# A change to a kernel

A Trainium2 kernel in raw Bass. Each change is traced through the code before it is run; then its result is given, and at the end why.

## The inputs

From the reference program:

~~~python
kernel_name = 'mk_gnn_preln_d1_gnn_r32_8086b9'
_drawn_inputs = setup_inputs
def setup_inputs(seed: int=0):
    np.random.seed(seed)
    _w = jnp.asarray
    def _rec_inputs():
        import jax
        import jax.numpy as jnp
        _gk = jax.random.key(seed)
        x = -0.000202 + 1 * jax.random.normal(jax.random.fold_in(_gk, 1), (50000, 128), jnp.float32)
        src = jax.random.randint(jax.random.fold_in(_gk, 2), (50000,), 0, 50000, jnp.int32)
        dst = jax.random.randint(jax.random.fold_in(_gk, 3), (50000,), 0, 50000, jnp.int32)
        _o = jnp.argsort(dst, stable=True)
        src = src[_o]
        dst = dst[_o]
        edge_attr_64 = 0.000155561 + 1.00019 * jax.random.normal(jax.random.fold_in(_gk, 11), (50000, 64), jnp.float32)
        return (x, src, dst, edge_attr_64)
    x, src, dst, edge_attr_64 = _rec_inputs()
    def _L0_gnn_setup():
        import jax, jax.numpy as jnp
        import numpy as np
        N_NODES, N_EDGES = (50000, 18750)
        NODE_DIM, EDGE_DIM = (128, 64)
        H, HD = (4, 32)
        key = jax.random.key(seed)
        k = jax.random.split(key, 6)
        node_features = jax.random.normal(k[0], (N_NODES, NODE_DIM), jnp.float32)
        edge_indices = jax.random.randint(k[1], (2, N_EDGES), 0, N_NODES, jnp.int32)
        edge_features = jax.random.normal(k[2], (N_EDGES, EDGE_DIM), jnp.float32)
        W_node = jax.random.normal(k[3], (H * HD, NODE_DIM), jnp.float32) / np.sqrt(NODE_DIM).astype(np.float32)
        W_edge = jax.random.normal(k[4], (H * HD, EDGE_DIM), jnp.float32) / np.sqrt(EDGE_DIM).astype(np.float32)
        a = jax.random.normal(k[5], (H, 3 * HD), jnp.float32)
        return {'node_features': node_features, 'edge_indices': edge_indices, 'edge_features': edge_features, 'W_node': W_node, 'W_edge': W_edge, 'a': a}
    _L0_gnn_all = _L0_gnn_setup()
    _L0_gnn_in = {k: v for k, v in _L0_gnn_all.items() if k in ('W_node', 'W_edge', 'a')}
    del _L0_gnn_all
    return {'x': x, 'src': src, 'dst': dst, 'edge_attr_64': edge_attr_64, 'L0_gnn_W_node': _L0_gnn_in['W_node'], 'L0_gnn_W_edge': _L0_gnn_in['W_edge'], 'L0_gnn_a': _L0_gnn_in['a']}
def setup_inputs(seed=0):
    import zlib
    import numpy as np
    out = dict(_drawn_inputs(seed))
    spreads = {}
    factors = {}
    for name, (base, spread) in spreads.items():
        noise = np.random.default_rng([zlib.crc32(name.encode()), seed]).standard_normal(out[name].shape)
        drawn = base * np.exp(spread * noise) if base else spread * noise
        out[name] = jnp.asarray(drawn.astype(out[name].dtype))
    for name, factor in factors.items():
        out[name] = (out[name] * factor).astype(out[name].dtype)
    return out
~~~

## The kernel

This version passes the check below. Parts that the changes do not touch are left out, as marked.

~~~python
import itertools
import concourse.bass as bass
from concourse import mybir
from contextlib import ExitStack
LOOP = 15
class Step:
    def __init__(self, turn, at):
        self.turn, self.at = turn, at
    def __add__(self, n):
        return Step(self.turn, self.at + n)
    def value(self, scale=1, plus=0):
        const = scale * self.at + plus
        return const if self.turn is None else self.turn * (LOOP * scale) + const
    def turns(self, ring, scale=1, plus=0):
        const = scale * (self.at // ring) + plus
        return const if self.turn is None else self.turn * (LOOP // ring * scale) + const
def general_path(nc, x, src, dst, edge, out, flag, w_h, w_tgt, w_edge, ident, ones, ring, banks):
    f32, i32 = mybir.dt.float32, mybir.dt.int32
    ALU, ACT, AX = mybir.AluOpType, mybir.ActivationFunctionType, mybir.AxisListType
    N, D = x.shape
    E, K = edge.shape
    H = w_tgt.shape[1]
    HD = D // H
    HC = D + H
    EPS = 1e-5
    NEWTON = 3
    GT = 125
    TILES = E // GT
    assert TILES * GT == E and N == E
    node_table = nc.dram_tensor("node_table_scratch", (N, HC + H), f32, kind="Internal").ap()
    max_table = nc.dram_tensor("max_table_scratch", (N, H), f32, kind="Internal").ap()
    sum_table = nc.dram_tensor("sum_table_scratch", (N, H + 1), f32, kind="Internal").ap()
    edge_scratch = nc.dram_tensor("edge_scratch", (E, K), f32, kind="Internal").ap()
    ctx = ExitStack()
    with ctx:
        used = 0
        def tile(width):
            nonlocal used
            used += width
            return ring[0:GT, used - width:used]
        def sem(name):
            return ctx.enter_context(nc.semaphore(name))
        rows, centred, squares, relu, relu_T = tile(D), tile(D), tile(D), tile(D), ring[0:D, 4 * D:4 * D + GT]
        used += D
        total, mean, square_sum, variance, rstd, root = (tile(1) for _ in range(6))
# ... lines 46 to 51 left out
        z_a, z_b, att, positive, tile_max, old_max, new_max = (tile(H) for _ in range(7))
# ... lines 53 to 71 left out
        def applies(engine):
            return engine.If(engine.value_load(flag[0:1, 0:1], min_val=0, max_val=1) < 1)
# ... lines 74 to 88 left out
                def load_ids(t, loaded):
                    here = bass.ds(t * GT, GT)
                    sp.dma_start(src_id, src[here].unsqueeze(1)).then_inc(loaded, 16)
                    sp.dma_start(dst_id, dst[here].unsqueeze(1)).then_inc(loaded, 16)
                    sp.dma_start(dst_ids, dst[here].unsqueeze(0).broadcast_to([GT, GT])).then_inc(loaded, 16)
                    return here
# ... lines 95 to 117 left out
            def gather(tile, table, ids, gathered):
                gp.indirect_dma_start(out=tile, out_offset=None, in_=table,
                                      in_offset=bass.IndirectOffsetOnAxis(ap=ids, axis=0)).then_inc(gathered, 16)
            def scatter(table, tile, ids, written):
                gp.indirect_dma_start(out=table, out_offset=bass.IndirectOffsetOnAxis(ap=ids, axis=0), in_=tile,
                                      in_offset=None).then_inc(written, 16)
# ... lines 124 to 153 left out
            def same_destination(t, steps, k):
                nc.vector.tensor_copy(dst_f, dst_id).then_inc(steps, 1)
                nc.vector.tensor_copy(dst_fs, dst_ids).then_inc(steps, 1)
                dve.wait_ge(steps, k(2))
                nc.vector.tensor_scalar(equal, dst_fs, dst_f, None, ALU.is_equal).then_inc(steps, 1)
# ... lines 159 to 254 left out
        def _(act):
            with applies(act):
                with act.Fori(0, TILES) as t:
                    act.wait_ge(b_diff, t + 1)
                    nc.scalar.activation(ex[:, 0:H], diff, ACT.Exp).then_inc(b_exp, 1)
                with act.Fori(0, TILES) as t:
                    act.wait_ge(c_gathered, t * (4 * 16) + 4 * 16)
                    nc.scalar.activation(em, dst_max, ACT.Exp, scale=-1.0).then_inc(c_exp, 1)
# ... lines 263 to 284 left out
def gat_layer(nc, x, src, dst, edge, w_node, w_edge, att, out):
    f32, i32, bf16 = mybir.dt.float32, mybir.dt.int32, mybir.dt.bfloat16
    ALU, ACT, AX = mybir.AluOpType, mybir.ActivationFunctionType, mybir.AxisListType
    N, D = x.shape
    E, K = edge.shape
    H = att.shape[0]
    HD = D // H
    EPS = 1e-5
    NEWTON = 3
    P = 128
    NT = 100
    UNITS = N // NT
    GU = 4
    STEPS = UNITS // GU
    GB = 5
    BU = GU * GB
    BATCHES = STEPS // GB
    UH = BU * H
    LONG = 3 * GB
    BR = LONG // GB
    SHORT = 3
    TURNED, MULTIPLIED, WEIGHED, SUMMED = 1, 2, 2 * GB + 1, 2 * GB + 2
    HC = D + H
    UC, UP = 4, UNITS // 4
    BL = 125
    NB = E // BL
    BP, BC = 100, NB // 100
    assert UNITS * NT == N and STEPS * GU == UNITS and BATCHES * GB == STEPS and NB * BL == E
    assert UC * UP == UNITS and BP * BC == NB and 2 * K == P and D == P and N == E
    start_scratch = nc.dram_tensor("window_start_scratch", (UNITS,), i32, kind="Internal").ap()
    flag_scratch = nc.dram_tensor("same_as_before_scratch", (UNITS, H, P + 1), f32, kind="Internal").ap()
    rel_scratch = nc.dram_tensor("relative_node_scratch", (UNITS * P,), bf16, kind="Internal").ap()
    ctx = ExitStack()
    with ctx:
        def sb(name, shape, dt=f32):
            return ctx.enter_context(nc.sbuf_tensor(name, shape, dt))
        def pb(name, shape, dt=f32):
            return ctx.enter_context(nc.psum_tensor(name, shape, dt))
        def sem(name):
            return ctx.enter_context(nc.semaphore(name))
        ident = sb("ident", [P, P])
        node_iota = sb("node_iota", [P, NT])
# ... lines 327 to 334 left out
        w_h = sb("w_h", [D, HC])
        w_tgt = sb("w_tgt", [D, H])
        w_edge2 = sb("w_edge2", [P, 2, H])
        dst_a = sb("dst_a", [BP, BC * BL], i32)
        pivot = sb("pivot", [BP, BC])
        below = sb("below", [UP, NB])
        block = sb("block", [UP, UC])
        block_i = sb("block_i", [UP, UC], i32)
        block_row = sb("block_row", [UP, UC, BL], i32)
        inblock = sb("inblock", [UP, UC])
        first = sb("first", [UP, UC])
        first_i = sb("first_i", [UP, UC], i32)
        dst_win = sb("dst_win", [UP, UC, P], i32)
        src_win = sb("src_win", [UP, UC, P], i32)
        src_winf = sb("src_winf", [UP, UC, P])
        dst_rel = sb("dst_rel", [UP, UC, P])
        same = sb("same", [UP, UC, P + 1])
        rel_bf = sb("rel_bf", [UP, UC, P], bf16)
        rel_col = sb("rel_col", [P, UNITS])
        src_col = sb("src_col", [P, UNITS], i32)
        starts = sb("starts", [1, UNITS], i32)
        idx = sb("idx", [P, BR, BU], i32)
        xs = sb("xs", [P, GB, GU, D])
        xn = sb("xn", [NT, BR, BU, D])
        hs = sb("hs", [P, BR, BU, HC])
        o = sb("o", [NT, GB, GU, D])
        mask = sb("mask", [P, BR, BU, NT])
        rel_row = sb("rel_row", [NT, GB, GU, P], bf16)
        maskT = sb("maskT", [NT, BR, BU, P], bf16)
        moments = sb("moments", [P, BR, BU, 2, 2, 3])
        wcol = sb("wcol", [P, BR, BU, H])
        rstd = sb("rstd", [P, BR, BU, 2])
        flags = sb("flags", [UH, BR, P + 1])
        early = hs[:, :, :, :].rearrange("p b u c -> p (b u c)")
        order = early[0:UP, 0:UC * (P - 1)].rearrange("p (c e) -> p c e", c=UC)
        inside = early[0:UP, UC * P:2 * UC * P]
        inversions = sb("inversions", [UP, 1])
        from_first = sb("from_first", [UP, 1])
        past_last = sb("past_last", [UP, 1])
# ... lines 374 to 390 left out
        z_src = sb("z_src", [P, BU, H])
        z_tgt = sb("z_tgt", [P, BU, H])
        z_a = sb("z_a", [P, BU, H])
        z_b = sb("z_b", [P, BU, H])
        z_l = sb("z_l", [P, BU, H])
# ... lines 396 to 415 left out
        p_out = pb("p_out", [P, GU, D])
        p_att = pb("p_att", [P, 512])
# ... lines 418 to 420 left out
        p_edge = p_att[:, 0:BR * UH].rearrange("p (b u h) -> p b u h", b=BR, u=BU)
        p_tgt = p_att[0:NT, BR * UH:(BR + 1) * UH].rearrange("p (u h) -> p u h", u=BU)
        p_z3 = p_z[:, 0:3 * UH].rearrange("p (u k h) -> p u k h", u=BU, k=3)
        pz_T = p_z[0:UH, 3 * UH:3 * UH + P]
# ... lines 425 to 446 left out
        h_done, h_sb, tgt_done, edge_done = sem("h_done"), sem("h_sb"), sem("tgt_done"), sem("edge_done")
        v_ready, sums_done, out_ready = sem("v_ready"), sem("sums_done"), sem("out_ready")
        gathers_begun = sem("gathers_begun")
        idx_ready, var4_ready, guess_ready, rstd_steps = sem("idx_ready"), sem("var4_ready"), sem("guess_ready"), sem("rstd_steps")
        tgt_steps, tgt3_ready, z3_done = sem("tgt_steps"), sem("tgt3_ready"), sem("z3_done")
        z_steps, z_ready, z_T, flag_steps = sem("z_steps"), sem("z_ready"), sem("z_T"), sem("flag_steps")
        max_steps, mseg_ready, diff_ready = sem("max_steps"), sem("mseg_ready"), sem("diff_ready")
        em_ready, ex_ready = sem("em_ready"), sem("ex_ready")
        sum_steps, wrow_ready, w_T, w_col = sem("sum_steps"), sem("wrow_ready"), sem("w_T"), sem("w_col")
        held_steps, held_ready, held_summed, holds_ready = (sem("held_steps"), sem("held_ready"), sem("held_summed"),
                                                            sem("holds_ready"))
        windows = ExitStack()
        windows_path = windows.enter_context(nc.Block())
        def pipeline(engine, step):
            head, last = SUMMED + LONG - 1, STEPS + SUMMED + 1
            turns = (STEPS - 1 - head) // LOOP
            for t in range(head):
                step(Step(None, t), t)
            with engine.Fori(0, turns) as turn:
                for t in range(head, head + LOOP):
                    step(Step(turn, t), t)
            for t in range(head + turns * LOOP, last):
                step(Step(None, t), t)
        def within(s, at_least=0):
            return s.turn is not None or at_least <= s.at < STEPS
        def wait(engine, semaphore, value):
            if not isinstance(value, int) or value > 0:
                engine.wait_ge(semaphore, value)
        def place(s):
            return (s.at // GB) % BR, slice(s.at % GB * GU, s.at % GB * GU + GU)
        @windows_path.sync
        def _(sp):
# ... lines 479 to 498 left out
            def load_nodes(s):
                b, us = place(s)
                wait(sp, sums_done, s.value(1, 1 - LONG))
                sp.dma_start(xn[:, b, us, :],
                             x[bass.ds(s.value(GU * NT), GU * NT), :].rearrange("(u n) d -> n u d", u=GU)
                             ).then_inc(node_loaded[s.at % LONG], 16)
            def load_edges(s):
                wait(sp, edge_T, s.value(1, 1 - GB))
                for u in range(GU):
                    start = sp.value_load(starts[0:1, bass.ds(s.value(GU, u), 1)], min_val=0, max_val=E - P)
                    sp.dma_start(ef[:, s.at % GB, u, :], edge[bass.ds(start, P), :]).then_inc(edge_loaded[s.at % GB], 16)
            def load_rows(s):
                wait(sp, maskT_ready, s.value(1, 1 - GB))
                sp.dma_start(rel_row[:, s.at % GB, :, :].rearrange("n u e -> n (u e)"),
                             rel_scratch[bass.ds(s.value(GU * P), GU * P)].unsqueeze(0).broadcast_to([NT, GU * P])
                             ).then_inc(rel_loaded[s.at % GB], 16)
            def load_flags(s):
                wait(sp, wrow_ready, s.turns(GB, 1, 1 - BR))
                sp.dma_start(flags[:, (s.at // GB) % BR, :],
                             flag_scratch[bass.ds(s.turns(GB, BU), BU), :, :].rearrange("u h e -> (u h) e")
                             ).then_inc(flags_loaded[(s.at // GB) % BR], 16)
            def step(t, at):
                for s in ([t, t + 1] if t.turn is None and at == 0 else []) + [t + 2]:
                    if within(s):
                        load_rows(s)
                        load_nodes(s)
                        load_edges(s)
                        if s.at % GB == 0:
                            load_flags(s)
                s = t + -SUMMED
                if within(s):
                    sp.wait_ge(out_ready, s.value(1, 1))
                    sp.dma_start(out[bass.ds(s.value(GU * NT), GU * NT), :].rearrange("(u n) d -> n u d", u=GU),
                                 o[:, s.at % GB, :, :]).then_inc(out_stored[s.at % GB], 16)
            pipeline(sp, step)
            for i in range(GB):
                sp.wait_ge(out_stored[i], 16 * len(range(i, STEPS, GB)))
        @windows_path.gpsimd
        def _(gp):
            nc.gpsimd.memset(ones[:, :], 1.0).then_inc(pool_const, 1)
            nc.gpsimd.iota(node_iota[:, :], pattern=[[1, NT]], base=0, channel_multiplier=0,
                           allow_small_or_imprecise_dtypes=True).then_inc(pool_const, 1)
            nc.gpsimd.iota(node_number[:, :], pattern=[[0, 1]], base=0, channel_multiplier=1,
                           allow_small_or_imprecise_dtypes=True).then_inc(pool_const, 1)
# ... lines 543 to 558 left out
            def gather(s):
                b, us = place(s)
                wait(gp, idx_ready, s.turns(GB, 1, 1))
                wait(gp, src_relu, s.value(1, 1 - GB))
                gp.sem_inc(gathers_begun, 1)
                for i, u in enumerate(range(us.start, us.stop)):
                    gp.indirect_dma_start(out=xs[:, s.at % GB, i, :], out_offset=None, in_=x,
                                          in_offset=bass.IndirectOffsetOnAxis(ap=idx[:, b, u:u + 1], axis=0)
                                          ).then_inc(src_gathered[s.at % GB], 16)
            def step(t, at):
                if t.turn is None and at == 0:
                    for k in range(3):
                        gather(t + k)
                if within(t + 3):
                    gather(t + 3)
            pipeline(gp, step)
        @windows_path.vector
        def _(dve):
# ... lines 577 to 643 left out
            def statistics(s, chain):
                b, us = place(s)
                dve.wait_ge(src_gathered[s.at % GB], s.turns(GB, 16 * GU, 16 * GU))
                flat = moments[:, b, :, :, :, :].rearrange("p u a c m -> p u a (c m)")
                for i, u in enumerate(range(us.start, us.stop)):
                    nc.vector.bn_stats(flat[:, u, 0, :], xs[:, s.at % GB, i, :]).then_inc(stats_raw, 1)
                    next(chain, None)
                dve.wait_ge(node_loaded[s.at % LONG], s.turns(LONG, 16, 16))
                for u in range(us.start, us.stop):
                    nc.vector.bn_stats(flat[0:NT, u, 1, :], xn[:, b, u, :]).then_inc(stats_raw, 1)
                    next(chain, None)
            def means(s):
                b, us = place(s)
                half = moments[:, b, us, :, :, :]
                wait(dve, node_relu, s.value(1, 1 - SHORT))
                dve.wait_ge(stats_raw, s.value(2 * GU, 2 * GU))
                nc.vector.scalar_tensor_tensor(negmean2[:, s.at % SHORT, :, :], half[:, :, :, 0, 1], -1.0, half[:, :, :, 1, 1],
                                               ALU.mult, ALU.subtract).then_inc(means_ready, 1)
            def masks(s, chain):
                b, us = place(s)
                wait(dve, sums_done, s.value(1, 1 - LONG))
                nc.vector.tensor_tensor(mask[:, b, us, :], node_iota[:, :].unsqueeze(1).broadcast_to([P, GU, NT]),
                                        rel_col[:, bass.ds(s.value(GU), GU)].unsqueeze(2).broadcast_to([P, GU, NT]),
                                        ALU.is_equal).then_inc(mask_ready, 1)
                next(chain, None)
                dve.wait_ge(rel_loaded[s.at % GB], s.turns(GB, 16, 16))
                wait(dve, z3_done, s.turns(GB, 1, 1 - BR))
                nc.vector.tensor_scalar(maskT[:, b, us, :], rel_row[:, s.at % GB, :, :], node_number[:, 0:1], None,
                                        ALU.is_equal).then_inc(maskT_ready, 1)
            def weigh(s):
                b, us = place(s)
                dve.wait_ge(w_col, s.turns(GB, 1, 1))
                wait(dve, sums_done, s.value(1, 1 - SHORT))
                nc.vector.tensor_tensor(v[:, s.at % SHORT, :, :].rearrange("p u (h j) -> p u h j", h=H),
                                        hs[:, b, us, 0:D].rearrange("p u (h j) -> p u h j", h=H),
                                        wcol[:, b, us, :].unsqueeze(3).broadcast_to([P, GU, H, HD]),
                                        ALU.mult).then_inc(v_ready, 1)
            def batch_of(s):
                return (s.at // GB) % BR, s.turns(GB)
            def variances(s):
                b, _ = batch_of(s)
                half = moments[:, b, :, :, :, :]
                k = lambda n: s.turns(GB, 4 + 3 * NEWTON, n)
                dve.wait_ge(means_ready, s.turns(GB, GB, GB))
                nc.vector.tensor_tensor(r4[:, :, :], half[:, :, :, 0, 1], half[:, :, :, 1, 1], ALU.subtract).then_inc(rstd_steps, 1)
                nc.vector.tensor_tensor(var4[:, :, :], half[:, :, :, 0, 2], half[:, :, :, 1, 2], ALU.add).then_inc(rstd_steps, 1)
                yield
                dve.wait_ge(rstd_steps, k(2))
                nc.vector.tensor_tensor(r4[:, :, :], r4[:, :, :], r4[:, :, :], ALU.mult).then_inc(rstd_steps, 1)
                nc.vector.tensor_scalar(var4[:, :, :], var4[:, :, :], 4.0 / D, 4.0 * EPS, ALU.mult, ALU.add).then_inc(rstd_steps, 1)
                yield
                dve.wait_ge(rstd_steps, k(4))
                nc.vector.tensor_tensor(var4[:, :, :], var4[:, :, :], r4[:, :, :], ALU.add).then_inc(var4_ready, 1)
                yield
                dve.wait_ge(var4_ready, s.turns(GB, 1, 1))
                nc.vector.tensor_scalar(rstd[:, b, :, :].bitcast(i32), var4[:, :, :].bitcast(i32), -0.5, float(0x5F3759DF),
                                        ALU.mult, ALU.add).then_inc(guess_ready, 1)
            def inverse_deviations(s):
                b, _ = batch_of(s)
                r = rstd[:, b, :, :]
                k = lambda n: s.turns(GB, 4 + 3 * NEWTON, n)
                dve.wait_ge(guess_ready, s.turns(GB, 1, 1))
                for i in range(NEWTON):
                    nc.vector.tensor_tensor(r4[:, :, :], r, r, ALU.mult).then_inc(rstd_steps, 1)
                    yield
                    dve.wait_ge(rstd_steps, k(5 + 3 * i))
                    nc.vector.scalar_tensor_tensor(r4[:, :, :], r4[:, :, :], -0.5, var4[:, :, :], ALU.mult, ALU.mult).then_inc(rstd_steps, 1)
                    yield
                    dve.wait_ge(rstd_steps, k(6 + 3 * i))
                    nc.vector.scalar_tensor_tensor(r, r4[:, :, :], 1.5, r, ALU.add, ALU.mult).then_inc(rstd_steps, 1)
                    yield
                    dve.wait_ge(rstd_steps, k(7 + 3 * i))
            def targets(s):
                b, _ = batch_of(s)
                dve.wait_ge(tgt_done, s.turns(GB, GB, GB))
                wait(dve, z3_done, s.turns(GB))
                k = lambda n: s.turns(GB, 5, n)
                nc.vector.tensor_tensor(tgt[:, :, :], p_tgt, rstd[0:NT, b, :, 1].unsqueeze(2).broadcast_to([NT, BU, H]),
                                        ALU.mult).then_inc(tgt_steps, 1)
                yield
                dve.wait_ge(tgt_steps, k(1))
                nc.vector.tensor_copy(tgt3[:, :, 0, :], tgt[:, :, :]).then_inc(tgt_steps, 1)
                yield
                dve.wait_ge(tgt_steps, k(2))
                nc.vector.tensor_tensor(tgt_rest[:, :, :], tgt[:, :, :], tgt3[:, :, 0, :], ALU.subtract).then_inc(tgt_steps, 1)
                yield
                dve.wait_ge(tgt_steps, k(3))
                nc.vector.tensor_copy(tgt3[:, :, 1, :], tgt_rest[:, :, :]).then_inc(tgt_steps, 1)
                yield
                dve.wait_ge(tgt_steps, k(4))
                nc.vector.tensor_tensor(tgt_rest2[:, :, :], tgt_rest[:, :, :], tgt3[:, :, 1, :], ALU.subtract).then_inc(tgt_steps, 1)
                yield
                dve.wait_ge(tgt_steps, k(5))
                nc.vector.tensor_copy(tgt3[:, :, 2, :], tgt_rest2[:, :, :]).then_inc(tgt3_ready, 1)
            def attention(s):
                b, _ = batch_of(s)
                k = lambda n: s.turns(GB, 4, n)
                dve.wait_ge(h_sb, s.turns(GB, GB, GB))
                nc.vector.tensor_tensor(z_src[:, :, :], hs[:, b, :, D:HC], rstd[:, b, :, 0].unsqueeze(2).broadcast_to([P, BU, H]),
                                        ALU.mult).then_inc(z_steps, 1)
                dve.wait_ge(edge_done, s.turns(GB, GB, GB))
                dve.wait_ge(z3_done, s.turns(GB, 1, 1))
                yield
                dve.wait_ge(z_steps, k(1))
                nc.vector.tensor_tensor(z_a[:, :, :], z_src[:, :, :], p_edge[:, b, :, :], ALU.add).then_inc(z_steps, 1)
                nc.vector.tensor_reduce(z_tgt[:, :, :], p_z3.rearrange("p u k h -> p u h k"), axis=AX.X, op=ALU.add).then_inc(z_steps, 1)
                yield
                dve.wait_ge(z_steps, k(3))
                nc.vector.tensor_tensor(z_b[:, :, :], z_a[:, :, :], z_tgt[:, :, :], ALU.add).then_inc(z_steps, 1)
                yield
                dve.wait_ge(z_steps, k(4))
                wait(dve, z_T, s.turns(GB))
                nc.vector.scalar_tensor_tensor(z_l[:, :, :], z_b[:, :, :], 0.2, z_b[:, :, :], ALU.mult, ALU.max).then_inc(z_ready, 1)
            def segments(s):
                b, _ = batch_of(s)
                dve.wait_ge(flags_loaded[b], s.turns(LONG, 16, 16))
                nc.vector.tensor_scalar(isend[:, :], flags[:, b, 1:P + 1], -1.0, 1.0, ALU.mult, ALU.add).then_inc(flag_steps, 1)
                nc.vector.tensor_tensor_scan(cfwd[:, :], flags[:, b, 0:P], ones[0:UH, :], 0.0, ALU.mult, ALU.add).then_inc(flag_steps, 1)
            def maxima(s):
                b, _ = batch_of(s)
                k = lambda n: s.turns(GB, 2, n)
                dve.wait_ge(z_T, s.turns(GB, 1, 1))
                nc.vector.tensor_tensor_scan(mfwd[:, :], flags[:, b, 0:P], pz_T, 0.0, ALU.mult, ALU.max).then_inc(max_steps, 1)
                yield
                dve.wait_ge(max_steps, k(1))
                dve.wait_ge(flag_steps, k(1))
                nc.vector.tensor_tensor(mend[:, :], mfwd[:, :], isend[:, :], ALU.mult).then_inc(max_steps, 1)
                yield
                dve.wait_ge(max_steps, k(2))
                wait(dve, em_ready, s.turns(GB))
                nc.vector.tensor_tensor_scan(mseg[:, ::-1], flags[:, b, 1:P + 1][:, ::-1], mend[:, ::-1], 0.0,
                                             ALU.mult, ALU.max).then_inc(mseg_ready, 1)
                yield
                dve.wait_ge(mseg_ready, s.turns(GB, 1, 1))
                wait(dve, ex_ready, s.turns(GB))
                nc.vector.tensor_tensor(diff[:, :], pz_T, mseg[:, :], ALU.subtract).then_inc(diff_ready, 1)
            def normalise(s):
                b, _ = batch_of(s)
                k = lambda n: s.turns(GB, 6, n)
                dve.wait_ge(ex_ready, s.turns(GB, 1, 1))
                nc.vector.tensor_tensor_scan(sfwd[:, :], flags[:, b, 0:P], ex[:, :], 0.0, ALU.mult, ALU.add).then_inc(sum_steps, 1)
                dve.wait_ge(em_ready, s.turns(GB, 1, 1))
                dve.wait_ge(flag_steps, s.turns(GB, 2, 2))
                nc.vector.scalar_tensor_tensor(rest[:, :], cfwd[:, :], float(E), em[:, :], ALU.subtract, ALU.mult).then_inc(sum_steps, 1)
                yield
                dve.wait_ge(sum_steps, k(2))
                nc.vector.tensor_tensor(den[:, :], sfwd[:, :], rest[:, :], ALU.subtract).then_inc(sum_steps, 1)
                yield
                dve.wait_ge(sum_steps, k(3))
                nc.vector.tensor_tensor(dend[:, :], den[:, :], isend[:, :], ALU.mult).then_inc(sum_steps, 1)
                yield
                dve.wait_ge(sum_steps, k(4))
                nc.vector.tensor_tensor_scan(dseg[:, ::-1], flags[:, b, 1:P + 1][:, ::-1], dend[:, ::-1], 0.0,
                                             ALU.mult, ALU.add).then_inc(sum_steps, 1)
                yield
                dve.wait_ge(sum_steps, k(5))
                nc.vector.reciprocal(rden[:, :], dseg[:, :]).then_inc(sum_steps, 1)
                yield
                dve.wait_ge(sum_steps, k(6))
                wait(dve, w_T, s.turns(GB))
                nc.vector.tensor_tensor(wrow[:, :], ex[:, :], rden[:, :], ALU.mult).then_inc(wrow_ready, 1)
            def weight_columns(s):
                b, _ = batch_of(s)
                dve.wait_ge(w_T, s.turns(GB, 1, 1))
                nc.vector.tensor_tensor(wcol[:, b, :, :], pw_c, rstd[:, b, :, 0].unsqueeze(2).broadcast_to([P, BU, H]),
                                        ALU.mult).then_inc(w_col, 1)
            def step(t, at):
                g = at % GB
                last_batch = t + -GB
                closing = at >= GB and within(last_batch + -g)
                ended = at >= 2 * GB and within(last_batch + -GB + -g)
                chain = iter(())
                if ended and g == 0:
                    chain = normalise(last_batch + -GB)
                if ended and g == 1:
                    weight_columns(last_batch + -GB)
                if closing and g == 1:
                    chain = inverse_deviations(last_batch)
                if closing and g == 3:
                    chain = attention(last_batch)
                if closing and g == 4:
                    chain = maxima(last_batch)
                if within(t):
                    statistics(t, chain)
                    means(t)
                    if g == 0 and at > 0 and within(t + GB):
                        nc.vector.tensor_copy(idx[:, (at // GB + 1) % BR, :],
                                              src_col[:, bass.ds(t.turns(GB, BU, BU), BU)]).then_inc(idx_ready, 1)
                    if g == GB - 1:
                        chain = itertools.chain(chain, variances(t))
                    if g == 1 and closing:
                        chain = itertools.chain(chain, targets(last_batch))
                    next(chain, None)
                    masks(t, chain)
                    next(chain, None)
                elif closing and g == 1:
                    chain = itertools.chain(chain, targets(last_batch))
                if closing and g == 2:
                    segments(last_batch)
                for _ in chain:
                    pass
                if within(t + -WEIGHED):
                    weigh(t + -WEIGHED)
            pipeline(dve, step)
        @windows_path.scalar
        def _(act):
            def relu_rows(s):
                b, us = place(s)
                act.wait_ge(means_ready, s.value(1, 1))
                wait(act, src_T, s.value(1, 1 - SHORT))
                for i, u in enumerate(range(us.start, us.stop)):
                    last = nc.scalar.activation(rs[:, s.at % SHORT, i, :], xs[:, s.at % GB, i, :], ACT.Relu, scale=2.0, bias=negmean2[:, s.at % SHORT, i, 0:1])
                last.then_inc(src_relu, 1)
                wait(act, node_T, s.value(1, 1 - SHORT))
                for i, u in enumerate(range(us.start, us.stop)):
                    last = nc.scalar.activation(rn[:, s.at % SHORT, i, :], xn[:, b, u, :], ACT.Relu, scale=2.0, bias=negmean2[0:NT, s.at % SHORT, i, 1:2])
                last.then_inc(node_relu, 1)
            def step(t, at):
                g = at % GB
                if at >= GB and within(t + -GB + -g) and g == 4:
                    act.wait_ge(mseg_ready, t.turns(GB))
                    wait(act, wrow_ready, t.turns(GB, 1, -1))
                    nc.scalar.activation(em[:, :], mseg[:, :], ACT.Exp, scale=-1.0).then_inc(em_ready, 1)
                    act.wait_ge(diff_ready, t.turns(GB))
                    nc.scalar.activation(ex[:, :], diff[:, :], ACT.Exp).then_inc(ex_ready, 1)
                if within(t):
                    relu_rows(t)
                s = t + -SUMMED
                if within(s):
                    act.wait_ge(sums_done, s.value(1, 1))
                    wait(act, out_stored[s.at % GB], s.turns(GB, 16))
                    nc.scalar.copy(o[:, s.at % GB, :, :], p_out[0:NT, :, :]).then_inc(out_ready, 1)
                s = t + -MULTIPLIED
                if within(s):
                    b, us = place(s)
                    act.wait_ge(h_done, s.value(1, 1))
                    wait(act, v_ready, s.value(1, 1 - LONG))
                    nc.scalar.copy(hs[:, b, us, :].rearrange("p (q u) c -> p q u c", q=2), ph).then_inc(h_sb, 1)
                s = t + -TURNED
                if within(s):
                    act.wait_ge(edge_T, s.value(1, 1))
                    wait(act, edge_done, s.value(1, 1 - SHORT))
                    nc.scalar.copy(efT[:, s.at % SHORT, :, :], pe_T).then_inc(edge_T_sb, 1)
                    act.wait_ge(src_T, s.value(1, 1))
                    wait(act, h_done, s.value(1, 1 - SHORT))
                    nc.scalar.copy(rsT[:, s.at % SHORT, :, :], p_src[:, :, :]).then_inc(src_T_sb, 1)
                    act.wait_ge(node_T, s.value(1, 1))
                    wait(act, tgt_done, s.value(1, 1 - SHORT))
                    nc.scalar.copy(rnT[:, s.at % SHORT, :, :], pn).then_inc(node_T_sb, 1)
            pipeline(act, step)
        @windows_path.tensor
        def _(pe):
# ... lines 896 to 913 left out
            for c in range(UC):
                last = nc.tensor.transpose(p_src[:, :, :].rearrange("p u e -> p (u e)")[:, c * UP:(c + 1) * UP],
                                           dst_rel[:, c, :], ident[0:UP, 0:UP])
            last.then_inc(rel_turned, 1)
            pe.wait_ge(held_ready, 1)
            nc.tensor.matmul(p_node[0:1, 0:1], held[:, :], ones[0:UP, 0:1], start=True, stop=True).then_inc(held_summed, 1)
            pe.wait_ge(w_ready, 4)
            pe.wait_ge(cols_ready, 2)
            pe.wait_ge(holds_ready, 1)
            def sums(s):
                b, us = place(s)
                wait(pe, out_ready, s.value())
                pe.wait_ge(node_loaded[s.at % LONG], s.turns(LONG, 16, 16))
                pe.wait_ge(v_ready, s.value(1, 1))
                for i, u in enumerate(range(us.start, us.stop)):
                    nc.tensor.matmul(p_out[0:NT, i, :], ident[0:NT, 0:NT], xn[:, b, u, :], start=True, stop=False)
                    last = nc.tensor.matmul(p_out[0:NT, i, :], mask[:, b, u, :], v[:, s.at % SHORT, i, :], start=False, stop=True)
                last.then_inc(sums_done, 1)
            def products(s):
                b, us = place(s)
                pe.wait_ge(src_T_sb, s.value(1, 1))
                wait(pe, h_sb, s.value())
                for i in range(GU):
                    last = nc.tensor.matmul(ph[:, i // 2, i % 2, :], rsT[:, s.at % SHORT, i, :], w_h[:, :], start=True, stop=True)
                last.then_inc(h_done, 1)
                pe.wait_ge(edge_T_sb, s.value(1, 1))
                wait(pe, tgt_steps, s.turns(GB, 5, -4))
                for q in range(2):
                    u = us.start + 2 * q
                    last = nc.tensor.matmul(p_edge[:, b, u:u + 2, :], efT[:, s.at % SHORT, q, :], w_edge2[:, :, :],
                                            start=True, stop=True)
                last.then_inc(edge_done, 1)
                pe.wait_ge(node_T_sb, s.value(1, 1))
                for i, u in enumerate(range(us.start, us.stop)):
                    last = nc.tensor.matmul(p_tgt[:, u, :], rnT[:, s.at % SHORT, i, :], w_tgt[:, :], start=True, stop=True)
                last.then_inc(tgt_done, 1)
            def transposes(s):
                b, us = place(s)
                pe.wait_ge(edge_loaded[s.at % GB], s.turns(GB, 16 * GU, 16 * GU))
                wait(pe, edge_T_sb, s.value())
                for q in range(2):
                    last = nc.tensor.transpose(pe_T[:, q, :], ef[:, s.at % GB, 2 * q:2 * q + 2, :].rearrange("p u k -> p (u k)"),
                                               ident[:, :])
                last.then_inc(edge_T, 1)
                pe.wait_ge(src_relu, s.value(1, 1))
                wait(pe, src_T_sb, s.value())
                for i in range(GU):
                    last = nc.tensor.transpose(p_src[:, i, :], rs[:, s.at % SHORT, i, :], ident[:, :])
                last.then_inc(src_T, 1)
                pe.wait_ge(node_relu, s.value(1, 1))
                wait(pe, node_T_sb, s.value())
                for i in range(GU):
                    last = nc.tensor.transpose(pn[:, i, :], rn[:, s.at % SHORT, i, :], ident[0:NT, 0:NT])
                last.then_inc(node_T, 1)
            def step(t, at):
                g = at % GB
                if within(t + -SUMMED):
                    sums(t + -SUMMED)
                batch = at >= GB and within(t + -GB + -g)
                b = (at // GB - 1) % BR
                if batch and g == 3:
                    pe.wait_ge(z_ready, t.turns(GB))
                    nc.tensor.transpose(pz_T, z_l[:, :, :].rearrange("p u h -> p (u h)"), ident[:, :]).then_inc(z_T, 1)
                if within(t + -MULTIPLIED):
                    products(t + -MULTIPLIED)
                if batch and g == 2:
                    pe.wait_ge(tgt3_ready, t.turns(GB))
                    pe.wait_ge(maskT_ready, t.turns(GB, GB))
                    wait(pe, w_col, t.turns(GB, 1, -1))
                    for u in range(BU):
                        last = nc.tensor.matmul(p_z3[:, u, :, :], maskT[:, b, u, :], tgt3[:, u, :, :], start=True, stop=True)
                    last.then_inc(z3_done, 1)
                if within(t + -TURNED):
                    transposes(t + -TURNED)
                if g == 0 and at >= 2 * GB and within(t + -2 * GB):
                    pe.wait_ge(wrow_ready, t.turns(GB, 1, -1))
                    nc.tensor.transpose(pw_c.rearrange("p u h -> p (u h)"), wrow[:, :], ident[0:UH, 0:UH]).then_inc(w_T, 1)
            pipeline(pe, step)
        windows.close()
        general_path(nc, x, src, dst, edge, out, windows_hold, w_h[:, :], w_tgt[:, :], w_edge2[:, 0, :], ident, ones,
                     hs[:, :, :, :].rearrange("p b u c -> p (b u c)"), (p_node, p_misc))
_INS = ['x', 'src', 'dst', 'edge_attr_64', 'L0_gnn_W_node', 'L0_gnn_W_edge', 'L0_gnn_a']
def kernel(**inputs):
# ... lines 997 to 1002 left out
    for name in _INS:
        a = _np.ascontiguousarray(inputs[name])
        arrays[f"in_{name}_dram"] = a
        args.append(nc.dram_tensor(f"in_{name}_dram", a.shape, _mybir.dt.from_np(a.dtype), kind="ExternalInput").ap())
    out = nc.dram_tensor("out_0_dram", arrays["in_x_dram"].shape, _mybir.dt.float32, kind="ExternalOutput").ap()
# ... lines 1008 to 1011 left out
~~~

## The check

Each version is built for the chip and then run in the instruction-level simulator with its race detector on. The run must end, and the outputs must be finite and agree with the reference within bounds. A version can fail by a data race, a semaphore race, a deadlock, NaN or inf, wrong values, a read of memory that it has not written, or a refusal by the build. The simulator fills memory that was never written with NaN and refuses most reads of bytes that still belong to an earlier tile.

## Change 1, to the kernel above

~~~diff
--- before.py
+++ after.py
@@ -1,4 +1,5 @@
 import itertools
+import numpy as np
 import concourse.bass as bass
 from concourse import mybir
 from contextlib import ExitStack
@@ -302,8 +303,10 @@
     UH = BU * H
     LONG = 3 * GB
     BR = LONG // GB
-    SHORT = 3
-    TURNED, MULTIPLIED, WEIGHED, SUMMED = 1, 2, 2 * GB + 1, 2 * GB + 2
+    SHORT = 5
+    TURNED, MULTIPLIED, WEIGHED, SUMMED = 1, 2, 2 * GB, 2 * GB + 1
+    COPIED, STORED = SUMMED + 1, SUMMED + 2
+    AHEAD = 3
     HC = D + H
     UC, UP = 4, UNITS // 4
     BL = 125
@@ -335,21 +338,12 @@
         w_h = sb("w_h", [D, HC])
         w_tgt = sb("w_tgt", [D, H])
         w_edge2 = sb("w_edge2", [P, 2, H])
-        dst_a = sb("dst_a", [BP, BC * BL], i32)
         pivot = sb("pivot", [BP, BC])
-        below = sb("below", [UP, NB])
         block = sb("block", [UP, UC])
         block_i = sb("block_i", [UP, UC], i32)
-        block_row = sb("block_row", [UP, UC, BL], i32)
         inblock = sb("inblock", [UP, UC])
         first = sb("first", [UP, UC])
         first_i = sb("first_i", [UP, UC], i32)
-        dst_win = sb("dst_win", [UP, UC, P], i32)
-        src_win = sb("src_win", [UP, UC, P], i32)
-        src_winf = sb("src_winf", [UP, UC, P])
-        dst_rel = sb("dst_rel", [UP, UC, P])
-        same = sb("same", [UP, UC, P + 1])
-        rel_bf = sb("rel_bf", [UP, UC, P], bf16)
         rel_col = sb("rel_col", [P, UNITS])
         src_col = sb("src_col", [P, UNITS], i32)
         starts = sb("starts", [1, UNITS], i32)
@@ -358,7 +352,7 @@
         xn = sb("xn", [NT, BR, BU, D])
         hs = sb("hs", [P, BR, BU, HC])
         o = sb("o", [NT, GB, GU, D])
-        mask = sb("mask", [P, BR, BU, NT])
+        mask = sb("mask", [P, SHORT, GU, NT])
         rel_row = sb("rel_row", [NT, GB, GU, P], bf16)
         maskT = sb("maskT", [NT, BR, BU, P], bf16)
         moments = sb("moments", [P, BR, BU, 2, 2, 3])
@@ -366,8 +360,24 @@
         rstd = sb("rstd", [P, BR, BU, 2])
         flags = sb("flags", [UH, BR, P + 1])
         early = hs[:, :, :, :].rearrange("p b u c -> p (b u c)")
-        order = early[0:UP, 0:UC * (P - 1)].rearrange("p (c e) -> p c e", c=UC)
-        inside = early[0:UP, UC * P:2 * UC * P]
+        early_used = 0
+        def early_table(shape, dt=f32):
+            nonlocal early_used
+            size = int(np.prod(shape[1:]))
+            flat = early[0:shape[0], early_used:early_used + size].bitcast(dt)[:, 0:size]
+            early_used += size
+            return flat if len(shape) == 2 else flat.rearrange("p (c e) -> p c e", c=shape[1])
+        dst_a = early_table([BP, BC * BL], i32)
+        below = early_table([UP, NB])
+        block_row = early_table([UP, UC, BL], i32)
+        dst_win = early_table([UP, UC, P], i32)
+        src_win = early_table([UP, UC, P], i32)
+        src_winf = early_table([UP, UC, P])
+        dst_rel = early_table([UP, UC, P])
+        same = early_table([UP, UC, P + 1])
+        rel_bf = early_table([UP, UC, P], bf16)
+        order = early_table([UP, UC, P - 1])
+        inside = early_table([UP, UC * P])
         inversions = sb("inversions", [UP, 1])
         from_first = sb("from_first", [UP, 1])
         past_last = sb("past_last", [UP, 1])
@@ -458,7 +468,7 @@
         windows = ExitStack()
         windows_path = windows.enter_context(nc.Block())
         def pipeline(engine, step):
-            head, last = SUMMED + LONG - 1, STEPS + SUMMED + 1
+            head, last = STORED + LONG - 1, STEPS + STORED
             turns = (STEPS - 1 - head) // LOOP
             for t in range(head):
                 step(Step(None, t), t)
@@ -518,14 +528,14 @@
                              flag_scratch[bass.ds(s.turns(GB, BU), BU), :, :].rearrange("u h e -> (u h) e")
                              ).then_inc(flags_loaded[(s.at // GB) % BR], 16)
             def step(t, at):
-                for s in ([t, t + 1] if t.turn is None and at == 0 else []) + [t + 2]:
+                for s in ([t + n for n in range(AHEAD)] if t.turn is None and at == 0 else []) + [t + AHEAD]:
                     if within(s):
                         load_rows(s)
                         load_nodes(s)
                         load_edges(s)
                         if s.at % GB == 0:
                             load_flags(s)
-                s = t + -SUMMED
+                s = t + -STORED
                 if within(s):
                     sp.wait_ge(out_ready, s.value(1, 1))
                     sp.dma_start(out[bass.ds(s.value(GU * NT), GU * NT), :].rearrange("(u n) d -> n u d", u=GU),
@@ -659,13 +669,14 @@
                 dve.wait_ge(stats_raw, s.value(2 * GU, 2 * GU))
                 nc.vector.scalar_tensor_tensor(negmean2[:, s.at % SHORT, :, :], half[:, :, :, 0, 1], -1.0, half[:, :, :, 1, 1],
                                                ALU.mult, ALU.subtract).then_inc(means_ready, 1)
-            def masks(s, chain):
+            def masks(s):
                 b, us = place(s)
-                wait(dve, sums_done, s.value(1, 1 - LONG))
-                nc.vector.tensor_tensor(mask[:, b, us, :], node_iota[:, :].unsqueeze(1).broadcast_to([P, GU, NT]),
+                wait(dve, sums_done, s.value(1, 1 - SHORT))
+                nc.vector.tensor_tensor(mask[:, s.at % SHORT, :, :], node_iota[:, :].unsqueeze(1).broadcast_to([P, GU, NT]),
                                         rel_col[:, bass.ds(s.value(GU), GU)].unsqueeze(2).broadcast_to([P, GU, NT]),
                                         ALU.is_equal).then_inc(mask_ready, 1)
-                next(chain, None)
+            def row_masks(s):
+                b, us = place(s)
                 dve.wait_ge(rel_loaded[s.at % GB], s.turns(GB, 16, 16))
                 wait(dve, z3_done, s.turns(GB, 1, 1 - BR))
                 nc.vector.tensor_scalar(maskT[:, b, us, :], rel_row[:, s.at % GB, :, :], node_number[:, 0:1], None,
@@ -814,15 +825,9 @@
                 ended = at >= 2 * GB and within(last_batch + -GB + -g)
                 chain = iter(())
                 if ended and g == 0:
-                    chain = normalise(last_batch + -GB)
-                if ended and g == 1:
                     weight_columns(last_batch + -GB)
-                if closing and g == 1:
-                    chain = inverse_deviations(last_batch)
-                if closing and g == 3:
-                    chain = attention(last_batch)
-                if closing and g == 4:
-                    chain = maxima(last_batch)
+                if closing:
+                    chain = (inverse_deviations, targets, attention, maxima, normalise)[g](last_batch)
                 if within(t):
                     statistics(t, chain)
                     means(t)
@@ -831,18 +836,15 @@
                                               src_col[:, bass.ds(t.turns(GB, BU, BU), BU)]).then_inc(idx_ready, 1)
                     if g == GB - 1:
                         chain = itertools.chain(chain, variances(t))
-                    if g == 1 and closing:
-                        chain = itertools.chain(chain, targets(last_batch))
                     next(chain, None)
-                    masks(t, chain)
+                    row_masks(t)
                     next(chain, None)
-                elif closing and g == 1:
-                    chain = itertools.chain(chain, targets(last_batch))
-                if closing and g == 2:
+                if closing and g == 1:
                     segments(last_batch)
                 for _ in chain:
                     pass
                 if within(t + -WEIGHED):
+                    masks(t + -WEIGHED)
                     weigh(t + -WEIGHED)
             pipeline(dve, step)
         @windows_path.scalar
@@ -860,7 +862,7 @@
                 last.then_inc(node_relu, 1)
             def step(t, at):
                 g = at % GB
-                if at >= GB and within(t + -GB + -g) and g == 4:
+                if at >= GB and within(t + -GB + -g) and g == 3:
                     act.wait_ge(mseg_ready, t.turns(GB))
                     wait(act, wrow_ready, t.turns(GB, 1, -1))
                     nc.scalar.activation(em[:, :], mseg[:, :], ACT.Exp, scale=-1.0).then_inc(em_ready, 1)
@@ -868,7 +870,7 @@
                     nc.scalar.activation(ex[:, :], diff[:, :], ACT.Exp).then_inc(ex_ready, 1)
                 if within(t):
                     relu_rows(t)
-                s = t + -SUMMED
+                s = t + -COPIED
                 if within(s):
                     act.wait_ge(sums_done, s.value(1, 1))
                     wait(act, out_stored[s.at % GB], s.turns(GB, 16))
@@ -927,7 +929,7 @@
                 pe.wait_ge(v_ready, s.value(1, 1))
                 for i, u in enumerate(range(us.start, us.stop)):
                     nc.tensor.matmul(p_out[0:NT, i, :], ident[0:NT, 0:NT], xn[:, b, u, :], start=True, stop=False)
-                    last = nc.tensor.matmul(p_out[0:NT, i, :], mask[:, b, u, :], v[:, s.at % SHORT, i, :], start=False, stop=True)
+                    last = nc.tensor.matmul(p_out[0:NT, i, :], mask[:, s.at % SHORT, i, :], v[:, s.at % SHORT, i, :], start=False, stop=True)
                 last.then_inc(sums_done, 1)
             def products(s):
                 b, us = place(s)
@@ -967,15 +969,8 @@
                 last.then_inc(node_T, 1)
             def step(t, at):
                 g = at % GB
-                if within(t + -SUMMED):
-                    sums(t + -SUMMED)
                 batch = at >= GB and within(t + -GB + -g)
                 b = (at // GB - 1) % BR
-                if batch and g == 3:
-                    pe.wait_ge(z_ready, t.turns(GB))
-                    nc.tensor.transpose(pz_T, z_l[:, :, :].rearrange("p u h -> p (u h)"), ident[:, :]).then_inc(z_T, 1)
-                if within(t + -MULTIPLIED):
-                    products(t + -MULTIPLIED)
                 if batch and g == 2:
                     pe.wait_ge(tgt3_ready, t.turns(GB))
                     pe.wait_ge(maskT_ready, t.turns(GB, GB))
@@ -983,10 +978,17 @@
                     for u in range(BU):
                         last = nc.tensor.matmul(p_z3[:, u, :, :], maskT[:, b, u, :], tgt3[:, u, :, :], start=True, stop=True)
                     last.then_inc(z3_done, 1)
+                if within(t + -MULTIPLIED):
+                    products(t + -MULTIPLIED)
                 if within(t + -TURNED):
                     transposes(t + -TURNED)
-                if g == 0 and at >= 2 * GB and within(t + -2 * GB):
-                    pe.wait_ge(wrow_ready, t.turns(GB, 1, -1))
+                if within(t + -SUMMED):
+                    sums(t + -SUMMED)
+                if batch and g == 2:
+                    pe.wait_ge(z_ready, t.turns(GB))
+                    nc.tensor.transpose(pz_T, z_l[:, :, :].rearrange("p u h -> p (u h)"), ident[:, :]).then_inc(z_T, 1)
+                if batch and g == 4:
+                    pe.wait_ge(wrow_ready, t.turns(GB))
                     nc.tensor.transpose(pw_c.rearrange("p u h -> p (u h)"), wrow[:, :], ident[0:UH, 0:UH]).then_inc(w_T, 1)
             pipeline(pe, step)
         windows.close()
~~~

### Trace

1. Hunks in order.
- `numpy` is imported.
- SHORT goes 3→5. WEIGHED=10, SUMMED=11, COPIED=12, STORED=13, AHEAD=3.
- Eleven setup tables are carved from `hs` by `early_table`.
- `mask` becomes a ring [P,5,4,100].
- `pipeline`: head=27, last=138.
- SP loads three steps ahead and stores at t-13.
- `masks` is split into `masks` (at t-10, before `weigh`) and `row_masks` (at t).
- DVE chains for g=0..4: inverse_deviations, targets, attention, maxima, normalise. `weight_columns` at g=0, `segments` at g=1.
- ACT runs the exps at g=3 and the `o` copy at t-12.
- PE order: z3 (g=2), products, transposes, sums, `pz_T` (g=2), `pw_c` (g=4).

2. Loop bounds. STEPS=125, turns=(124-27)//15=6, so the loop covers 27..116 and the tail 117..137. The largest look-ahead in the loop is t+5=121. The last store is s=124 at t=137, the last copy at t=136. Batch 24 closes at 125..129, `weight_columns` runs at 130, `weigh(124)` at 134, `sums(124)` at 135. Ring lengths 5, 15 and BR=3 batches all fit LOOP=15. Every step is covered.

3. Early tables. Sizes in words: 500+400+500+512×4+516+512+508+512=5496. A row of `hs` holds 3×20×132=7920, and the carves are disjoint. `rel_bf` is a 512-word region bitcast to 1024 bf16 and sliced to 512, starting 4-byte aligned.
Can the first `hs` write overtake a reader? ACT writes `hs[:,0,0:4]` (words 0..527) for s=0 after `h_done>=1`. PE raises that only after `cols_ready>=2` and `holds_ready>=1`. Batch 0 reaches word 2639, covering `dst_a` to `src_win` and the start of `src_winf`. `same` (3448..3963) and `rel_bf` (3964..4475) lie in batch 1, written from s=6 on. `rel_bf` feeds `rel_scratch`, and the `rel_row` loads precede `maskT_ready`. `same` feeds `flag_scratch`, read by `load_flags(0)`. The setup writers, readers and waits (lines 479-498, 543-558, 577-643, 896-913) are left out, so this ordering cannot be closed or shown broken from the printed lines.

4. Space. The removed tables free about 17 KiB. `mask` drops from 24000 to 8000 bytes per partition. The SHORT rings (`v`, `rs`, `rn`, `rsT`, `rnT`, `efT`, `negmean2`) each gain two slots of at most 2 KiB, at most about 24 KiB. The net is a reduction.

5. `mask` ring. `masks(s)` waits `sums_done>=s-4`, so `sums(s-5)`, the last reader of the slot, is complete. No printed line waits on `mask_ready`. `sums(s)` waits `v_ready>=s+1`, raised by `weigh(s)`, the DVE instruction directly after `masks(s)`. The Trainium skill, page "PSUM — Partial Sum Buffer", states that the VectorE queue is strict FIFO. The skill's stale-read warning, on its page "VectorE: DVE Perf Modes", concerns a same-engine reader without a semaphore. Here the reader sits behind the completion increment of the later instruction, and the order rests on that.

6. Deadlock, batch 0, at=5..11.
- DVE at=5: `inverse_deviations` waits `guess_ready>=1`, raised at at=4.
- DVE at=6: `targets` needs `tgt_done>=5`, i.e. `products(4)` at PE at=6. That needs `node_T_sb>=5` from ACT at=5, which needs `means(5)` from DVE at=5. Met.
- PE at=7: z3 waits `tgt3_ready>=1` and `maskT_ready>=5`, both from earlier DVE steps. `products(5)` waits `tgt_steps>=1`, met.
- `transposes(6)` needs `src_relu>=7` from ACT at=6.
- `pz_T` waits `z_ready>=1`. DVE at=7 `attention` needs `h_sb>=5` (ACT at=6), `edge_done>=5` and `z3_done>=1` (top of PE at=7). Met.
- DVE at=8: `maxima` needs `z_T>=1`. ACT at=8 waits `mseg_ready` and `diff_ready`, both produced inside `statistics(8)`.
- DVE at=9: `normalise` waits `ex_ready`, `em_ready`, `flag_steps>=2`. PE at=9 ends on `wrow_ready>=1`.
- DVE at=10: `w_T>=1`, then `weigh(0)`. PE at=11: `sums(0)`.

No cycle appears.

7. Loads three ahead. SP step t waits:
- `load_rows(t+3)`: `maskT_ready>=t-1`, DVE step t-2.
- `load_nodes(t+3)`: `sums_done>=t-11`, PE step t-1.
- `load_edges(t+3)`: `edge_T>=t-1`, PE step t-1.
- `load_flags` for batch n at t=5n-3: `wrow_ready>=n-2`, DVE step 5n-6.
- Store of t-13: ACT step t-1.

PE step t-1 needs only edges of t-2 and relu of t-2. `sums(s)` at PE s+11 waits `out_ready>=s`, from ACT step s+11. That copy precedes ACT's copies of PE's products and transposes in its step, and of `sums` needs only `sums(s-1)`. The `o` copy waits on the store of s-5, issued at SP s+8. All dependencies point backwards.

8. `p_tgt` overwrite. `products(5)` writes `p_tgt` after `tgt_steps>=5n-4`=1, the read by `targets(0)`. The wait still holds.

9. Bank of `p_att` ([P,512], one bank holding `p_edge` columns 0..239 and `p_tgt` 240..319). The Trainium skill, page "PSUM — Partial Sum Buffer", says two engines on one bank and quadrant collide even at disjoint columns.
- The `targets` read lies between `tgt_done>=5` and the wait of `products(5)`, so it is exclusive.
- The `attention` read `z_a = z_src + p_edge[:, b]` at DVE at=7 waits `edge_done>=5` and `z3_done>=1`.
- In the passing order PE ran `products(5)`, then z3. The next `products(6)` came after `pe.wait_ge(z_ready)`. So `z3_done` put `products(5)` before the read and `z_ready` put `products(6)` after it.
- Now PE at=7 raises `z3_done`, then issues `products(5)`: matmuls into `p_edge[:,1,0:4]` and `p_tgt[:,0:4]`. Their waits are `src_T_sb`, `h_sb`, `edge_T_sb`, `tgt_steps`, `node_T_sb`. None follows the `z_a` instruction.
- The `z_ready` wait comes only at the end of that PE step. DVE's `edge_done>=5` covers `products(4)` only.

So the DVE read of columns 0..79 and the PE writes of columns 80..95 and 240..255, on all quadrants, are unordered and both released by `z3_done`. This occurs at batch 0 and in every later batch.

10. Bank of `p_z`.
- z3 waits `w_col>=n`, with n=turns-1.
- The `z_tgt` read lies between `z3_done` and `z_ready`, and `pz_T` follows it.
- The `maxima` reads precede `diff_ready`, then `ex_ready`, `wrow_ready` and `pw_c`.

The definition of `pw_c` is left out. The chain is serial in any case.

11. Single buffers. `isend` and `cfwd` are rewritten at at=11, after `normalise(0)` at at=9 and the `w_col` wait at at=10. `r4` and `var4`: `inverse_deviations(0)` ends with `rstd_steps>=13` before `variances(1)`, keeping 13 counts per batch. At g=4 the six yields of `normalise` finish inside `statistics`. `em` and `ex` wait `wrow_ready>=n`. These counts agree.

12. Weighing. No deadlock, bounds or space fault follows from the printed lines. The setup aliasing of step 3 is possible but undecided, and it would also be a race. The `p_att` conflict of step 9 is unordered on every schedule from at=7. The forecast is a data race in the form of a PSUM bank conflict between `products(5)` and the `p_edge` read in `attention`.

Verdict before the run: it fails with a data race (chance of passing: 17 in 100).

### Result

The version failed with a data race.

~~~text
PsumBankConflict: PSUM bank conflict (core 0): PE WRITE(p_att) and the earlier DVE READ(p_att) both use PSUM bank 7, partitions 0-31, and nothing orders them: the earlier instruction is DVE instruction #142 and engine PE is only synchronized with DVE instructions through #135.
Prior Instruction I-4976 : DVE TensorTensor wait:S[z_steps]>=1 out=[dt.float32@z_a_set:[[80, 128], [1, 80]]] in=[dt.float32@z_src_set:[[80, 128], [1, 80]], dt.float32@p_att_set:[[512, 128], [1, 80]]] op=AluOpType.add  update:S[z_steps]++1
Current Instruction I-8704 :  PE Matmult wait:S[tgt_steps]>=1 out=[dt.float32@p_att_set+80:[[512, 128], [1, 8]]] in=[dt.float32@w_edge2_set:[[8, 128], [1, 8]], dt.float32@efT_set:[[1280, 128], [1, 128]]] start_tensor_calc=True stop_tensor_calc=True tile_size=(128, 128) tile_position=(0, 0) 
~~~

## Trying a fix

Step 9 found it: the message's prior instruction is the `z_a` read of `p_att` columns 0 to 79, the current one `products(5)` at column 80, both released by `z3_done`. A repair must put `products` before z3 at g=2; `z_ready` then holds the next call.

~~~diff
--- before.py
+++ after.py
@@ -972,4 +972,6 @@
                 batch = at >= GB and within(t + -GB + -g)
                 b = (at // GB - 1) % BR
+                if within(t + -MULTIPLIED):
+                    products(t + -MULTIPLIED)
                 if batch and g == 2:
                     pe.wait_ge(tgt3_ready, t.turns(GB))
@@ -979,6 +981,4 @@
                         last = nc.tensor.matmul(p_z3[:, u, :, :], maskT[:, b, u, :], tgt3[:, u, :, :], start=True, stop=True)
                     last.then_inc(z3_done, 1)
-                if within(t + -MULTIPLIED):
-                    products(t + -MULTIPLIED)
                 if within(t + -TURNED):
                     transposes(t + -TURNED)
~~~

`z3_done` now follows `products(5)`, so `attention` reads `p_edge` after those writes, and `pz_T` waits `z_ready` before `products(6)`. At at=7 `products(5)` needs only ACT's at=6 copies and `tgt_steps>=1`, so no cycle arises, and no count or allocation changes. The early tables in `hs` and the left-out definition of `pw_c` stay undecided; the first fault could hide a later one, which is the main remaining risk. Chance of passing: 78 in 100.

The patched version passed the check.

The run confirms the cure: `products(5)` now precedes `z3_done`, as in the passing kernel, and no later fault shows in the simulator; the patched version was not run on a chip. The word "must" in the try is too strong: `products` could also stay behind z3 if PE waited there for the `z_a` read, for example on `z_ready`. And `products(5)` waits for no `z3_done`: it only follows the z3 matmuls in PE's queue, while DVE is released by `z3_done`. The patch adds no wait. It gives up one part of the change, z3 ahead of `products` at g=2, so the `p_z3` matmuls again queue behind the waits in `products`. The rest of the change stays, with `pz_T` at the end of that step.

## Why change 1 failed

The Trainium skill, page "PSUM — Partial Sum Buffer", gives the rule: two engines on one bank and quadrant need ordering, even at disjoint columns. In the passing kernel `z3_done` came after one `products` call and `pe.wait_ge(z_ready, ...)` before the next, so the read in `attention` stood between them.

By that page, a chip on which the two accesses overlap raises `PSUM_COLLISION` (status 1004) and the reader can get wrong data; not run.

The trace in hindsight. Step 9 decided it, with the right cause and the pair that the message names.

False:
- Step 9, "in every later batch": batches 0 to 23. At batch 24 (at=127) `products(125)` fails `within`, so no write competes.
- Step 11, "the six yields of `normalise`": there are five.
- Step 7, "PE step t-1 needs only edges of t-2 and relu of t-2": it also runs `products(t-3)` and `sums(t-12)` with their waits, and waits on DVE for `tgt3_ready`, `maskT_ready`, `w_col` (after batch 0) and `z_ready` when its own g is 2 and for `wrow_ready` when it is 4. The DVE work of step t-1 uses loads issued by SP step t-4, so no cycle arises.
- Step 2, "t+5=121": the only t+5 look-ahead, the `idx` copy, runs at g=0, in the loop last at t=115, so it reaches step 120. The bounds still hold.

Step 3 left the `early_table` aliasing open on left-out lines, as a possible second race. The patched version keeps that aliasing and the `mask` ring ordered through `v_ready` (step 5), and the simulator objects to neither. On a chip, not run. Step 10's "serial in any case" holds for the bank of `p_z` wherever `pw_c` lies: `pw_c` is written after `wrow_ready`, and the next `p_z3` matmuls wait for `w_col`.

To carry over. When a change reorders blocks inside an engine's step, list every PSUM bank that those blocks write, whatever its columns or views, and recheck each other engine's access to it against the matmuls now issued before and after. A wait placed for another buffer, here `z3_done` and `z_ready`, may have been what ordered the bank.
